# A change to a kernel

A Trainium2 kernel in raw Bass. Each change is traced through the code before it is run; then its result is given, and at the end why.

## The inputs

From the reference program:

~~~python
kernel_name = 'mk_seq_preln_d1_jaxref_r4_938cf9'
~~~

The reference program's inputs, by name, type and shape:

~~~text
L0_attn_hidden_states: float32 [8, 512, 512]
L0_attn_wq_a: float32 [384, 512]
L0_attn_q_norm_w: float32 [384]
L0_attn_wq_b: float32 [3072, 384]
L0_attn_wkv_a: float32 [192, 512]
L0_attn_kv_norm_w: float32 [128]
L0_attn_wkv_b: float32 [4096, 128]
L0_attn_wo: float32 [512, 2048]
L0_ffn_gate_w: float32 [512, 1536]
L0_ffn_up_w: float32 [512, 1536]
L0_ffn_down_w: float32 [1536, 512]
L0_ffn_gate_scale: float32 [1536]
L0_ffn_up_scale: float32 [1536]
L0_ffn_down_scale: float32 [512]
~~~

## The kernel

This version passes the check below. Parts that the changes do not touch are left out, as marked.

~~~python
from contextlib import ExitStack
import concourse.bass as bass
import numpy as np
from concourse import mybir
F32 = mybir.dt.float32
F16 = mybir.dt.float16
F8 = mybir.dt.float8e4
I32 = mybir.dt.int32
U16 = mybir.dt.uint16
ALU = mybir.AluOpType
ACT = mybir.ActivationFunctionType
AX_X = mybir.AxisListType.X
P = 128
B, S, H = 8, 512, 512
NH = 16
QL, KL = 384, 128
DN, DR, DV = 128, 64, 128
DQK = DN + DR
FF = 1536
NT = S // P
NK = H // P
NQ = QL // P
NF = FF // P
HR = DR // 2
EPS_LN = 1e-5
EPS_RMS = 1e-6
XS = 2.0**6
WS = 2.0**8
# ... lines 29 to 39 left out
NA = QL + KL + DR
# ... lines 41 to 51 left out
N_CT = NH + 1
CHUNK_ROT = 5
N_ROT = 2 * NT
N_ROT_FFN = 5
RSQRT_MAGIC = 0x5F3759DF
RSQRT_OPS = 12
RMS_N = RSQRT_OPS + 1
def build(nc, x, w_a, w_pe, w_nope, w_k, w_v, w_o, kv_norm_row, w_ffn, down_scale, consts, out):
    ctx = ExitStack()
    with ctx:
        def sb(name, shape, dt):
            return ctx.enter_context(nc.sbuf_tensor(name, shape, dt))
        def sem(name):
            return ctx.enter_context(nc.semaphore(name))
        WA = sb("WA", [P, 2, NK, QL + KL + DR], F16)
        WAB = sb("WAB", [P, 2, NH, QL], F16)
        WPE = sb("WPE", [P, 2, NQ, NH * DR], F16)
        WVO = sb("WVO", [P, NH, 2, H], F16)
        WFF = sb("WFF", [P, 3 * NK * FF], F16)
        W3 = WFF[:, :].rearrange("p (c w k f) -> p c w k f", c=NF, w=3, k=NK)
        WG, WU, WD = W3[:, :, 0], W3[:, :, 1], WFF[:, :].rearrange("p (c w d) -> p c w d", c=NF, w=3)[:, :, 2]
# ... lines 73 to 80 left out
        gsc, usc, ncol = const(NF), const(NF), const(NQ + 1)
        bn = sb("bn", [P, NT, 6], F32)
        mv = sb("mv", [P, NT, 2], F32)
# ... lines 84 to 95 left out
        arena = sb("arena", [P, ARENA_B // 4], F32)
        def carve(at, dt, *shape):
            size = {F32: 4, F16: 2, F8: 1, U16: 2}[dt]
            n = int(np.prod(shape))
            assert at % 4 == 0 and n * size % 4 == 0 and at + n * size <= ARENA_B, (at, shape)
            v = arena[:, at // 4:(at + n * size) // 4]
            if dt is not F32:
                v = v.bitcast(dt)
            if len(shape) == 1:
                return v
            names = "abcde"[:len(shape)]
            return v.rearrange(f"p ({' '.join(names)}) -> p {' '.join(names)}",
                               **{c: s for c, s in zip(names, shape)})
        at = [0]
# ... lines 110 to 116 left out
        PL = carve(o_pbuf + 16384, F16, 2, NT, S)
        XN2 = carve(o_pbuf, F32, NT, H)
# ... lines 119 to 143 left out
        QPE = carve(o_qpe, F16, NH, NT, 2 * DR)
# ... lines 145 to 147 left out
        o_pt = take(16384)
        PT = carve(o_pt, F16, 2, 2, NT, NT, P)
# ... lines 150 to 155 stand in the diff
        XR = carve(o_xr, F32, NT, H)
        XN = carve(o_xn, F32, NT, H)
        XT1 = carve(o_xn, F16, 2, NT, NK, P)
# ... lines 159 to 164 left out
        g_a = wff32[:, 0:NK * NA].rearrange("p (k n) -> p k n", k=NK)
# ... lines 166 to 181 left out
        bank = [ctx.enter_context(nc.psum_tensor(f"bank{i}", [P, 512], F32)) for i in range(4, 8)]
        SC = ctx.enter_context(nc.psum_tensor("scores", [P, 4, 512], F32))
        BQ, BC, BO, BT = bank
        OBANK = (BO, BT, BC, BO)
        OBANK_END = (BO, BT, BC, BQ)
        VBANK_END = ((BQ[:, :], BC[:, :]), (SC[:, 0], SC[:, 1]))
        RBANK = (BO[:, :], BT[:, :])
# ... lines 189 to 209 left out
        ld_x0 = [sem(f"ld_x0{t}") for t in range(NT)]
        ld_nope = [sem(f"ld_nope{q}") for q in range(4)]
        ld_o = [sem(f"ld_o{q}") for q in range(4)]
        class Chain:
            def __init__(self, eng, name, base):
                self.eng, self.sem, self.base, self.n = eng, s[name], base, 0
            def add(self, ins):
                self.n += 1
                ins.then_inc(self.sem, 1)
            def wait(self):
                self.eng.wait_ge(self.sem, self.base + self.n)
            def link(self, ins):
                self.add(ins)
                self.wait()
        def tile(t):
            return slice(t * P, (t + 1) * P)
# ... lines 226 to 234 left out
        def GBANK(c):
            return BO if c == 1 else BQ
        def UBANK(c):
# ... lines 238 to 264 stand in the diff
            sp.dma_start(g_pe[2], w_pe[:, 2]).then_inc(s["ld_pe"], 16)
            for q in range(4):
# ... lines 267 to 273 left out
            def rope_rows(i, par):
                if isinstance(i, int):
                    src = QPE[:, i].rearrange("p t d -> p (t d)")
                else:
                    src = QPE.rearrange("p h t d -> p (h t d)")[:, bass.ds(i * (NT * 2 * DR), NT * 2 * DR)]
                sp.sem_inc(s["turn"])
                sp.dma_start_transpose(Q1[:, par, :].rearrange("p (t q) -> p t q", t=NT), src).then_inc(q1_t[par], 16)
            def prob_rows_hi(g, par, half):
                two = slice(2 * half, 2 * half + 2)
# ... lines 283 to 286 left out
            def prob_rows_lo(g, par, half):
                two = slice(2 * half, 2 * half + 2)
# ... lines 289 to 305 left out
            def next_input(b):
# ... lines 307 to 310 left out
                for half in range(2):
                    two = slice(2 * half, 2 * half + 2)
                    sp.dma_start(XN[:, two], xb[bass.ds(b + 1, 1), :, two].rearrange("a p t d -> (a p) t d")).then_inc(
                        s["ld_x"], 16)
            def turn_input(b, p, stg):
                sp.wait_ge(s["xs"], (b + 1) * 2 * NT)
                for half in range(2):
                    two = slice(2 * half, 2 * half + 2)
# ... lines 319 to 321 left out
            def query_rows(a, half):
                two = slice(2 * half, 2 * half + 2)
# ... lines 324 to 338 left out
            def batch(b, last, first=False):
                base = b * NH
# ... lines 341 to 405 left out
        def _(pe):
            def absorbed_weights(m):
# ... lines 408 to 414 stand in the diff
                else:
                    pe.wait_ge(s["ab_cp"], (1, 6)[m - 10])
                dst = ab_step(m)[2]
                for i in range(4):
                    h = 4 * hq + i
                    r = pe.matmul(dst[:, tile(i)], lhsT=g_nope[:, h, tile(j)], rhs=g_k[:, h, :],
                                  start=True, stop=True)
                r.then_inc(s["ab_psum"], 1)
# ... lines 423 to 430 stand in the diff
                    pe.wait_ge(ld_o[h // 4], 16)
                pe.matmul(vo_step(h)[0], lhsT=g_v[:, h, :], rhs=g_o[:, h, :], start=True, stop=True).then_inc(s["vo_psum"], 1)
            def x_transposes(u, t, src):
                pe.wait_ge(s["xn"], u * NT + t + 1)
                for k in range(NK):
                    m = pe.transpose(SC[:, t, tile(k)], src[:, t, tile(k)], ident)
                m.then_inc(s["xtp"], 1)
            def latent(which, t, setup=False):
                xt = (lambda p, k: XT[:, p, k, tile(t)]) if setup else (lambda p, k: XT1[:, p, t, k, :])
                c0, c1 = (0, QL) if which == "q" else (QL, NA)
                dst = latent_banks(setup)[which][t][:, 0:c1 - c0]
# ... lines 442 to 444 left out
            def setup_latents():
                for t in range(NT):
# ... lines 447 to 452 stand in the diff
                half, t = n // NT, n % NT
                for j in range(NQ):
                    m = mul3(pe, dst, lambda p: QT[:, p, t, j, :],
                             lambda p: WPE[:, p, j, half * 512:(half + 1) * 512], j == 0, j == NQ - 1)
                m.then_inc(s["qpp"], 1)
            def setup_queries_and_keys():
                for m in range(8):
                    absorbed_weights(m)
                for n in range(NT):
# ... lines 462 to 473 stand in the diff
                absorb(1, 1)
                absorbed_weights(10)
            def rotated_ahead(a, n):
                if n == 0:
                    for half in range(2):
                        pe.wait_ge(qt_t[half], a * 32 + 32)
                elif n > 1:
                    pe.wait_ge(s["rot4"], a * N_ROT + n - 1)
                rotated(a, n, RBANK[n % 2])
# ... lines 483 to 492 left out
            def scores(b, pair, par):
# ... lines 494 to 496 left out
                for t in range(NT):
# ... lines 498 to 504 stand in the diff
                    pe.matmul(SC[:, t, :], lhsT=Q1[rows, par, tile(t)], rhs=KB[rows, :], start=True, stop=False)
                for t in range(NT):
                    dst = SC[:, t, :]
                    pe.matmul(dst, lhsT=Q1[:, par, tile(t)], rhs=KA[:, :], start=False, stop=False)
# ... lines 509 to 515 stand in the diff
                for j in range(NT):
                    pe.matmul(BC[:, :], lhsT=KV[:, 0, j, :], rhs=PT[:, par, 0, :, j, :], start=(j == 0), stop=False)
                    pe.matmul(BC[:, :], lhsT=KV[:, 1, j, :], rhs=PT[:, par, 0, :, j, :], start=False, stop=False)
# ... lines 519 to 526 stand in the diff
                    cols, two = slice(2 * half * P, 2 * half * P + 2 * P), slice(2 * half, 2 * half + 2)
                    for j in range(NT):
                        for m, (p, q) in enumerate(((0, 0), (1, 0), (0, 1))):
                            r = pe.matmul(dsts[half][:, cols], lhsT=KV[:, p, j, :], rhs=PT[:, par, q, two, j, :],
                                          start=(j == 0 and m == 0), stop=(j == NT - 1 and m == 2))
                    r.then_inc(s["ctp"], 1)
            def last_values(b):
# ... lines 534 to 542 stand in the diff
                        pe.wait_ge(s["ctl"], n)
                    pe.wait_ge(s["outr"], (b * NH + NH - 2) * NT + (t + 1 if k else 0))
                    mul3(pe, OBANK_END[t][:, :], lambda p: CT[:, p, tile(t)], lambda p: WVO[:, h, p, :], True,
                         True).then_inc(s["outp"], 1)
            def end_of_attention(b):
                final = NH // 2 - 1
                scores(b, final, 0)
                values(b, final - 1, 1)
                scores(b, final, 1)
# ... lines 552 to 560 stand in the diff
                    w = lambda p: WVO[:, h, p, :]
                else:
                    w = lambda p: WVO.rearrange("p h a n -> p (h a n)")[:, bass.ds(h * (2 * H) + p * H, H)]
                final = isinstance(h, int) and h == NH - 1
                n = b * N_CT + h + 1
                for t in range(NT):
# ... lines 567 to 572 left out
                    if t == 3:
                        pe.wait_ge(s["outr"], g * NT + 1)
                    mul3(pe, OBANK[t][:, :], lambda p: CT[:, p, tile(t)], w, True, True).then_inc(s["outp"], 1)
            def before(pair, par):
                return (pair, 0) if par else (pair - 1, 1)
            def head_step(b, pair, par, first=False, ahead=True, weights=False):
# ... lines 579 to 583 left out
                if weights and (pair * 2 + par + 2) % 4 == 0:
                    pe.wait_ge(s["ab_lo"], (pair * 2 + par + 2) // 4 * NQ)
# ... lines 586 to 589 left out
            def attention(b, last, first):
                base = b * NH
                pe.wait_ge(s["kt_t"], b * 32 + 32)
                if first:
                    scores(b, 0, 0)
                    absorbed_weights(11)
# ... lines 596 to 611 stand in the diff
                        head_step(b, i // 2, i % 2, weights=True)
# ... lines 613 to 624 left out
                lat = (b + 1) * (2 * NT)
                pe.wait_ge(s["xt1"], (b + 1) * 64)
                pe.wait_ge(s["qal"], base + NH)
# ... lines 628 to 636 left out
                ph = (base + NH - 1) * NT
                pe.wait_ge(s["ph"], ph + 1)
# ... lines 639 to 641 left out
                pe.wait_ge(s["ph"], ph + 2)
                latent("k", 1)
                pe.wait_ge(s["ph"], ph + 3)
                latent("q", 2)
                pe.wait_ge(s["lat"], lat + 2)
                latent("k", 2)
                pe.wait_ge(s["ph"], ph + 4)
                latent("q", 3)
                pe.wait_ge(s["outr"], ph + 2)
                latent("k", 3)
            def ffn(b, last, first):
                u = b + 1
# ... lines 654 to 675 stand in the diff
                        if c >= 2:
                            pe.wait_ge(s[freed], n if c > 2 else n - 1)
                        rounded(2 * c + (1 if freed == "gt" else 2))
                        for k in range(NK):
                            for p in range(2):
                                m = pe.matmul(dst[:, :], lhsT=w[:, c, k, :], rhs=XT[:, p, k, :],
                                              start=(k == 0 and p == 0), stop=(k == NK - 1 and p == 1))
                        m.then_inc(s["gu"], 1)
                def down(c):
# ... lines 685 to 687 left out
                    for t in range(NT):
                        for p in range(2):
                            m = pe.matmul(SC[:, t, :], lhsT=FU[:, c % 4, p, tile(t)], rhs=WD[:, c, :],
                                          start=(c == 0 and p == 0), stop=(c == NF - 1 and p == 1))
                        if c == NF - 1:
# ... lines 693 to 701 stand in the diff
                        if CHUNK_ROT <= c < CHUNK_ROT + N_ROT_FFN:
                            rotated_ahead(b + 1, c - CHUNK_ROT)
# ... lines 704 to 712 left out
                ffn(b, last, first)
# ... lines 714 to 720 stand in the diff
            batch(0, False, first=True)
            with pe.Fori(1, B - 1) as b:
# ... lines 723 to 725 left out
        def _(act):
            def absorbed_hi(m):
                act.wait_ge(s["ab_psum"], m + 1)
                _, _, src, dst, scale = ab_step(m)
                act.activation(dst(0), by_head(src), ACT.Copy, scale=scale).then_inc(s["w_hi"], 1)
            def absorbed_copy(m):
                act.wait_ge(s["ab_psum"], m + 1)
                _, _, src, _, scale = ab_step(m)
                act.activation(WST[m - N_AB_FIRST], src, ACT.Copy, scale=scale).then_inc(s["ab_cp"], 1)
            def output_hi(h):
                act.wait_ge(s["vo_psum"], h + 1)
                src, dst, scale = vo_step(h)
                act.activation(dst(0), src, ACT.Copy, scale=scale).then_inc(s["w_hi"], 1)
            def round_half(c):
                k, q = c % 2, f_set(c)
                if c == 0:
                    act.wait_ge(s["w_lo"], SETUP_N)
# ... lines 743 to 745 left out
                act.activation(f_b8[q], f_ring[q], ACT.Copy, scale=0.5, saturate=False).then_inc(s["f_b"], 1)
            def round_rest(c):
                k, q = c % 2, f_set(c)
                act.wait_ge(s["f_a"], c + 1)
                act.activation(WFF[:, c * FC:(c + 1) * FC], f_a8[q], ACT.Copy).then_inc(s["f_aw"], 1)
                act.wait_ge(s["f_b"], c + 1)
# ... lines 752 to 759 stand in the diff
            def latent(a, i, setup=False):
                which, t = latents_order(setup)[i]
                n, raw = (QL, QN[:, t, :]) if which == "q" else (KL, KRAW[:, t, :])
                src = latent_banks(setup)[which][t]
# ... lines 764 to 769 left out
                act.activation(raw, src[:, 0:QL if which == "q" else KL + DR], ACT.Copy).then_inc(s["lat"], 1)
# ... lines 771 to 783 left out
            def kpe_hi(a):
                act.wait_ge(s["kr"], a + 1)
                for half in range(2):
                    act.activation(KPN[:, :, half * DR:(half + 1) * DR], KR, ACT.Copy).then_inc(s["kph"], 1)
            def rot_hi(a, n):
                half, t = n // NT, n % NT
                act.wait_ge(s["rot"], a * 2 * N_ROT + 2 * n + 2)
                act.activation(QPE[:, half * 8:half * 8 + 8, t, DR * (t % 2):DR * (t % 2) + DR],
                               rot_buf(a, n).rearrange("p (h d) -> p h d", h=NH // 2), ACT.Copy).then_inc(s["qpeh"], 1)
            def rotation_weights_hi(j):
# ... lines 794 to 796 left out
                act.activation(WPE[:, 0, j, :], g_pe[j], ACT.Copy, scale=ncol[:, j:j + 1]).then_inc(s["w_hi"], 1)
            def setup_queries_and_keys():
                for i in range(NT):
                    latent(0, i, True)
                for j in range(2):
# ... lines 802 to 810 stand in the diff
                    queries_hi(0, t)
                absorbed_hi(1)
                absorbed_hi(2)
                for m in range(N_AB_FIRST, 8):
                    if m == 5:
                        act.wait_ge(s["w_lo"], N_A + N_PE)
# ... lines 817 to 827 left out
            def qa_hi(g, par):
                act.wait_ge(s["qap"], g + 1)
                act.activation(QA[:, par, 0, :], BQ[:, :], ACT.Copy, scale=QDOWN).then_inc(s["qah"], 1)
            def probs(g, par, first):
                for t in range(NT):
# ... lines 833 to 837 left out
                    act.activation(PH[:, par, t, :], SC[:, t, :], ACT.Exp, scale=EXP_SCALE,
                                   bias=shift[:, t:t + 1]).then_inc(s["ph"], 1)
# ... lines 840 to 849 left out
            def attention(b, last, first):
                base = b * NH
                if not first:
                    act.wait_ge(s["yo"], b * NT)
                probs(base, 0, True)
# ... lines 855 to 863 stand in the diff
                    probs(base + 1, 1, False)
                    rot_hi(b, N_ROT_FFN + 2)
# ... lines 866 to 892 left out
            def ffn(b, last, first):
# ... lines 894 to 928 left out
                if not last:
                    qa_hi((b + 1) * NH, 0)
                    qa_hi((b + 1) * NH + 1, 1)
            def batch(b, last, first=False):
# ... lines 933 to 945 stand in the diff
                batch(b, False)
            batch(B - 1, True)
        @block.vector
        def _(dve):
            def split_lo(dst, src, scale, hi):
                return dve.scalar_tensor_tensor(out=dst, in0=src, scalar=scale, in1=hi, op0=ALU.mult, op1=ALU.subtract)
            def weights_lo(n, src, dst, scale):
                dve.wait_ge(s["w_hi"], n + 1)
                split_lo(dst(1), src, scale, dst(0)).then_inc(s["w_lo"], 1)
# ... lines 955 to 971 left out
            def rsqrt(ch, v, n, eps, ops=range(RSQRT_OPS), at=0):
# ... lines 973 to 989 left out
            LN_N = 9 + RSQRT_OPS
            assert LN_N == 21
            def setup_stats():
                ch = Chain(dve, "ln_chain", 0)
                for t in range(NT):
                    dve.wait_ge(ld_x0[t], 16)
                    ch.add(dve.bn_stats(bn[:, t, :], XN[:, t, :]))
                ch.wait()
                ch.add(dve.memset(rs_t[:, 0:NT], 0.0))
                for t in range(NT):
                    ch.add(dve.bn_aggr(mv[:, t, :], bn[:, t, :]))
# ... lines 1001 to 1012 stand in the diff
            LN1_N = 22
            def next_norm(b, part):
# ... lines 1015 to 1021 left out
                if part < 2:
# ... lines 1023 to 1025 left out
                    ch.wait()
# ... lines 1027 to 1066 left out
            def rot_products(a, n, src):
                t = n % NT
                dve.wait_ge(s["qpp"], a * N_ROT + n + 1)
                if n >= 2:
                    dve.wait_ge(s["rot"], a * 2 * N_ROT + 2 * n - 2)
                pair = src.rearrange("p (h d two) -> p h d two", d=HR, two=2)
                for m, tab in enumerate((cosT, sinT)):
                    r = dve.tensor_tensor(
                        TRG[:, n % 2, m].rearrange("p (h d two) -> p h d two", d=HR, two=2), pair,
                        tab[:, t, :].unsqueeze(1).unsqueeze(3).broadcast_to((P, NH // 2, HR, 2)), ALU.mult)
                r.then_inc(s["rot4"], 1)
            def rot_lo(a, n):
                half, t = n // NT, n % NT
                heads = slice(half * 8, half * 8 + 8)
                dve.wait_ge(s["qpeh"], a * N_ROT + n + 1)
                hi, lo = (slice(DR * o, DR * o + DR) for o in (t % 2, 1 - t % 2))
                dve.tensor_tensor(QPE[:, heads, t, lo], rot_buf(a, n).rearrange("p (h d) -> p h d", h=NH // 2),
                                  QPE[:, heads, t, hi], ALU.subtract).then_inc(s["qpel"], 1)
            def output_lo(h):
                weights_lo(N_W + h, *vo_step(h))
# ... lines 1087 to 1092 stand in the diff
                setup_roots(1)
                rotation_weights_lo(0)
# ... lines 1095 to 1100 left out
                for m in range(N_AB_FIRST):
                    absorbed_lo(m)
# ... lines 1103 to 1109 stand in the diff
                rot_lo(0, 2)
                rot_lo(0, 3)
                cc.add(dve.scalar_tensor_tensor(out=usc, in0=usc, scalar=FS / (2 * XS * XS), in1=gsc, op0=ALU.mult,
                                                op1=ALU.mult))
                cc.wait()
                cc.link(dve.tensor_scalar(gsc, gsc, 0.5 / XS, None, ALU.mult))
                qa_lo(1, 1)
            def qa_lo(g, par):
                dve.wait_ge(s["qah"], g + 1)
                split_lo(QA[:, par, 1, :], BQ[:, :], QDOWN, QA[:, par, 0, :]).then_inc(s["qal"], 1)
            def maxima(g):
                for t in range(NT):
                    dve.wait_ge(s["sp"], NT * g + t + 1)
                    dve.tensor_reduce(mx[:, t:t + 1], SC[:, t, :], AX_X, ALU.max).then_inc(s["mxr"], 1)
                    dve.wait_ge(s["mxr"], NT * g + t + 1)
                    dve.tensor_scalar(shift[:, t:t + 1], mx[:, t:t + 1], -EXP_SCALE, LN_BOOST, ALU.mult,
                                      ALU.add).then_inc(s["shift"], 1)
            def sums_of_head(g, par):
                dve.wait_ge(s["ex"], NT * g + NT)
                dve.tensor_scalar(dsum[:], esum[:, par, :], KS * VS * CS, None, ALU.mult).then_inc(s["den"], 1)
                dve.wait_ge(s["den"], g + 1)
                dve.reciprocal(rden[:], dsum[:]).then_inc(s["rden"], 1)
            def context(n, cols, src=BC):
                dve.wait_ge(s["ctp"], n + 1)
                dve.tensor_scalar(CT[:, 0, cols], src[:, cols], CS, None, ALU.mult).then_inc(s["cth"], 1)
                dve.wait_ge(s["cth"], n + 1)
                split_lo(CT[:, 1, cols], src[:, cols], CS, CT[:, 0, cols]).then_inc(s["ctl"], 1)
            def add_out(g, t, banks=OBANK):
                if t == 0:
                    dve.wait_ge(s["rden"], g + 1)
                dve.wait_ge(s["outp"], g * NT + t + 1)
                dve.scalar_tensor_tensor(out=XR[:, t, :], in0=banks[t][:, :], scalar=rden[:, t:t + 1],
                                         in1=XR[:, t, :], op0=ALU.mult, op1=ALU.add).then_inc(s["outr"], 1)
# ... lines 1143 to 1167 left out
                    join_chunk(chunk)
            def attention(b, last, first):
# ... lines 1170 to 1187 stand in the diff
                    head_step(1, b, 1)
                    for n in range(N_ROT_FFN + 1, N_ROT):
                        rot_lo(b, n)
                start = 4 if first else 3
                for i in range(2, NH - 2 if last else NH):
# ... lines 1193 to 1214 stand in the diff
                    join_chunk(chunk_of(NH - 1))
                for half in range(2):
# ... lines 1217 to 1223 stand in the diff
                ch.add(dve.memset(rs_t[:, 0:NT], 0.0))
                for t in range(NT):
                    ch.add(dve.bn_aggr(mv[:, t, :], bn[:, t, :]))
                ch.wait()
# ... lines 1228 to 1234 stand in the diff
                    dve.wait_ge(s["th"], n + 1)
                    dve.scalar_tensor_tensor(out=GT[:, par, :], in0=TH[:, par, :], scalar=1.0, in1=GBANK(c)[:, :],
                                             op0=ALU.add, op1=ALU.mult).then_inc(s["gt"], 1)
                    dve.wait_ge(s["gt"], n + 1)
                    dve.wait_ge(s["gu"], 2 * n + 2)
# ... lines 1240 to 1273 left out
                if last:
                    for t in range(2, NT):
                        dve.wait_ge(s["yt"], b * NT + t + 1)
                        dve.tensor_tensor(XR[:, t, :], XR[:, t, :], YT[:, t], ALU.add).then_inc(s["yv"], 1)
                if not last:
# ... lines 1279 to 1297 stand in the diff
                batch(b, False)
            batch(B - 1, True)
        @block.gpsimd
# ... lines 1301 to 1307 stand in the diff
                pool.tensor_tensor(rq[:, :, 0], by_cos[:, :, 0], by_sin[:, :, 1], ALU.subtract).then_inc(s["rot"], 1)
                pool.tensor_tensor(rq[:, :, 1], by_sin[:, :, 0], by_cos[:, :, 1], ALU.add).then_inc(s["rot"], 1)
            def keys_rotate(a):
                pool.wait_ge(s["lat"], NT if isinstance(a, int) and a == 0 else (a + 1) * 2 * NT)
# ... lines 1312 to 1316 left out
                kc.wait()
# ... lines 1318 to 1320 left out
                kc.wait()
# ... lines 1322 to 1327 left out
            def head(g, par):
                for half in range(2):
                    if isinstance(g, int) and g == 0 and half == 1:
                        pool.wait_ge(s["ab_psum"], N_AB)
                    two = slice(2 * half, 2 * half + 2)
# ... lines 1333 to 1341 left out
            def absorbed_halves(m):
                pool.wait_ge(s["ab_cp"], m - N_AB_FIRST + 1)
                _, _, _, dst, _ = ab_step(m)
                pool.tensor_copy(dst(0), by_head(WST[m - N_AB_FIRST])).then_inc(s["ab_hi"], 1)
                pool.wait_ge(s["ab_hi"], m - N_AB_FIRST + 1)
                pool.tensor_tensor(dst(1), by_head(WST[m - N_AB_FIRST]), dst(0), ALU.subtract).then_inc(s["ab_lo"], 1)
            def next_norm(b, t, stg):
# ... lines 1349 to 1356 left out
                pool.tensor_copy(stg[:, 0, t, :], XN[:, t, :]).then_inc(s["xs"], 1)
                pool.wait_ge(s["xs"], n + 1)
                pool.tensor_tensor(stg[:, 1, t, :], XN[:, t, :], stg[:, 0, t, :], ALU.subtract).then_inc(s["xs"], 1)
            def attention(b, last, first):
                base = b * NH
                if not first:
                    rotate(b, N_ROT_FFN)
                start = 7
                stg = STG_FIRST if first else STG
# ... lines 1366 to 1376 stand in the diff
                    if first and 1 <= i <= NC_HEADS:
                        join_chunk(chunk_of(i))
# ... lines 1379 to 1426 left out
def kernel(**inputs):
# ... lines 1428 to 1431 left out
    def add(name, a):
        a = np.ascontiguousarray(a)
        arrays[name] = a
        args.append(nc.dram_tensor(name, a.shape, mybir.dt.from_np(a.dtype), kind="ExternalInput").ap())
# ... lines 1436 to 1448 left out
    gu = [rows(w[n]).reshape(P, NK, NF, P).transpose(0, 2, 1, 3).reshape(P, NF, 1, NK * P) for n in ("gate_w", "up_w")]
# ... lines 1450 to 1452 left out
    cols = [w[n].reshape(-1, P).T for n in ("gate_scale", "up_scale", "q_norm_w", "kv_norm_w")]
# ... lines 1454 to 1458 left out
~~~

## The check

Each version is built for the chip and then run in the instruction-level simulator with its race detector on. The run must end, and the outputs must be finite and agree with the reference within bounds. A version can fail by a data race, a semaphore race, a deadlock, NaN or inf, wrong values, a read of memory that it has not written, or a refusal by the build. The simulator fills memory that was never written with NaN and refuses most reads of bytes that still belong to an earlier tile.

## Change 1, to the kernel above

~~~diff
--- before.py
+++ after.py
@@ -150,6 +150,7 @@
         TRG = carve(o_pt + 8192, F32, 2, 2, S)
         QHL = carve(o_pt + 8192, F16, 2, NT, QL)
         ROT_FFN = carve(o_pt, F32, 2, S)
+        ROT_SETUP = carve(o_pt, F32, NT, S)
         ROT_HEADS = carve(o_xt, F32, 2, S)
         WST8 = carve(o_xr, F32, 8, S)
         XT = carve(o_xt, F16, 2, NK, S)
@@ -238,27 +239,30 @@
             return BT if c == 1 else BC
         def rot_buf(a, n):
             first = isinstance(a, int) and a == 0
-            if n < (NT if first else N_ROT_FFN):
+            if first and n < NT:
+                return ROT_SETUP[:, n]
+            if not first and n < N_ROT_FFN:
                 return ROT_FFN[:, n % 2]
             return (ROT_FIRST if first else ROT_HEADS)[:, n % 2]
         block = ctx.enter_context(nc.Block())
-        N_A, N_PE, N_AB, N_AB_FIRST = NK, NQ, NH // 4 * NQ, NQ
+        N_A, N_PE, N_AB, N_AB_FIRST = 2 * NK, NQ, NH // 4 * NQ, NQ
         N_W = N_A + N_PE + N_AB_FIRST
         SETUP_N = N_W + N_VO_SETUP
         def ab_step(m):
             hq, j = m // NQ, m % NQ
-            dst = (BQ[:, :], BT[:, :], BC[:, :], BO[:, :], SC[:, 0], SC[:, 1], SC[:, 2], BQ[:, :], BT[:, :], BC[:, :],
+            dst = (BQ[:, :], BT[:, :], BC[:, :], BO[:, :], SC[:, 0], SC[:, 1], SC[:, 2], SC[:, 3], BT[:, :], BC[:, :],
                    BO[:, :], BT[:, :])[m]
             return hq, j, dst, lambda p: WAB[:, p, 4 * hq:4 * hq + 4, tile(j)], ncol[:, j:j + 1]
         def by_head(v):
             return v.rearrange("p (h n) -> p h n", h=4)
         def vo_step(h):
-            return (BC if h == 0 else BT)[:, :], lambda p: WVO[:, h, p, :], ncol[:, NQ:NQ + 1]
+            return (BC if h < 2 else BT)[:, :], lambda p: WVO[:, h, p, :], ncol[:, NQ:NQ + 1]
         @block.sync
         def _(sp):
-            for t in (0, 2):
+            for t in range(NT):
                 sp.dma_start(XN[:, t], x[0, tile(t)]).then_inc(ld_x0[t], 16)
             sp.dma_start(cst[:], consts).then_inc(s["ld_const"], 16)
+            sp.dma_start(g_a, w_a).then_inc(s["ld_a"], 16)
             sp.dma_start(g_kn, kv_norm_row.broadcast_to((P, KL))).then_inc(s["ld_k"], 16)
             sp.dma_start(g_k, w_k).then_inc(s["ld_k"], 16)
             sp.dma_start(g_pe01, w_pe[:, 0:2]).then_inc(s["ld_pe"], 16)
@@ -408,7 +412,7 @@
                 hq, j = ab_step(m)[:2]
                 if j == 0:
                     pe.wait_ge(ld_nope[hq], 16)
-                if m < 7:
+                if m < 8:
                     pe.wait_ge(s["lat"], m + 1)
                 elif m < 10:
                     pe.wait_ge(s["w_lo"], N_A + N_PE + m - 6)
@@ -423,8 +427,10 @@
             def output_weights(h):
                 if h == 0:
                     pe.wait_ge(s["ld_v"], 16)
-                if h <= 1:
-                    pe.wait_ge(s["ab_cp"], 7 + 2 * h)
+                if h == 0:
+                    pe.wait_ge(s["ab_cp"], 7)
+                if h == 1:
+                    pe.wait_ge(s["w_lo"], N_W + 1)
                 if h > 1:
                     pe.wait_ge(s["outr"], (h - 2) * NT + 2)
                 if h % 4 == 0:
@@ -447,6 +453,7 @@
                     pe.wait_ge(s["xth"], t + 1)
                     pe.wait_ge(s["xtl"], t + 1)
                     latent("k", t, True)
+                pe.wait_ge(s["w_lo"], N_A)
                 for t in range(NT):
                     latent("q", t, True)
             def rotated(a, n, dst):
@@ -462,12 +469,10 @@
                     if n % 2 == 0:
                         pe.wait_ge(qt_t[n // 2], 32)
                     if n == 0:
-                        pe.wait_ge(s["lat"], 2 * NT)
-                    else:
-                        pe.wait_ge(s["ab_cp"], n + 1)
-                    rotated(0, n, SC[:, (n + 3) % NT, :])
+                        pe.wait_ge(s["w_lo"], N_A + N_PE)
+                    pe.wait_ge(s["ab_cp"], n + 2)
+                    rotated(0, n, SC[:, n, :])
                 pe.wait_ge(s["w_lo"], N_W)
-                pe.wait_ge(s["ab_cp"], 5)
                 absorb(0, 0)
                 absorbed_weights(8)
                 absorbed_weights(9)
@@ -498,7 +503,7 @@
                     if not (isinstance(pair, int) and pair == 0 and par == 0):
                         pe.wait_ge(s["ph"], g * NT + (t - NT + 1))
                     elif isinstance(b, int) and b == 0:
-                        pe.wait_ge(s["rot4"], (t + 1) % NT + 1)
+                        pe.wait_ge(s["rot4"], t + 1)
                     else:
                         pe.wait_ge(s["yt"], b * NT + (t - NT + 1))
                     rows = slice(DR * (t % 2), DR * (t % 2) + DR)
@@ -509,7 +514,9 @@
                     mul3(pe, dst, lambda p: QA[:, par, p, tile(t)], lambda p: KT[:, p, :], False, True).then_inc(s["sp"], 1)
             def values(b, pair, par):
                 g, n = b * NH + pair * 2 + par, b * N_CT + pair * 2 + par
-                if not (isinstance(g, int) and g == 0):
+                if isinstance(g, int) and g == 0:
+                    pe.wait_ge(s["w_lo"], SETUP_N)
+                else:
                     pe.wait_ge(s["outr"], g * NT)
                 for half in range(2):
                     pe.wait_ge(p_t[par][half], (b * (NH // 2) + pair + 1) * 32)
@@ -519,8 +526,8 @@
                     m = pe.matmul(BC[:, :], lhsT=KV[:, 0, j, :], rhs=PT[:, par, 1, :, j, :], start=False,
                                   stop=(j == NT - 1))
                 m.then_inc(s["ctp"], 1)
-            def values_by_halves(b, par, dsts, ready=()):
-                for half in range(2):
+            def values_by_halves(b, par, dsts, ready=(), halves=range(2)):
+                for half in halves:
                     pe.wait_ge(p_t[par][half], (b + 1) * (NH // 2) * 32)
                     if half < len(ready):
                         pe.wait_ge(*ready[half])
@@ -534,9 +541,9 @@
                 pe.wait_ge(s["outr"], (b * NH + NH - 1) * NT)
                 values_by_halves(b, 1, (BC, BQ), ((s["outr"], (b * NH + NH - 1) * NT),
                                                   (s["lat"], (b + 1) * (2 * NT) + 2)))
-            def end_project_out(b, k):
+            def end_project_out(b, k, half):
                 h = NH - 2 + k
-                for t in range(NT):
+                for t in (2 * half, 2 * half + 1):
                     if t % 2 == 0:
                         n = b * N_CT + NH - 2 + 2 * k + t // 2 + 1
                         pe.wait_ge(s["cth"], n)
@@ -552,9 +559,13 @@
                 project_out(b, final - 1, 1)
                 ph = (b * NH + NH - 1) * NT
                 values_by_halves(b, 0, VBANK_END[0], ((s["qal"], b * NH + NH), (s["outr"], (b * NH + NH - 2) * NT - 1)))
-                end_project_out(b, 0)
-                values_by_halves(b, 1, VBANK_END[1], ((s["ph"], ph + 1), (s["ph"], ph + 2)))
-                end_project_out(b, 1)
+                last = ((s["ph"], ph + 1), (s["ph"], ph + 2))
+                end_project_out(b, 0, 0)
+                values_by_halves(b, 1, VBANK_END[1], last, (0,))
+                end_project_out(b, 0, 1)
+                end_project_out(b, 1, 0)
+                values_by_halves(b, 1, VBANK_END[1], last, (1,))
+                end_project_out(b, 1, 1)
             def project_out(b, pair, par):
                 g, h = b * NH + pair * 2 + par, pair * 2 + par
                 if isinstance(h, int):
@@ -596,16 +607,17 @@
                     output_weights(0)
                     pe.wait_ge(s["ab_cp"], 8)
                     rotated_ahead(b, NT)
-                    output_weights(1)
                     absorb(2, base + 2)
-                    pe.wait_ge(s["w_lo"], SETUP_N)
+                    pe.wait_ge(s["ab_cp"], 9)
                     rotated_ahead(b, N_ROT_FFN)
                 else:
                     rotated_ahead(b, N_ROT_FFN)
                     scores(b, 0, 0)
                     absorb(2, base + 2)
-                for n in range(N_ROT_FFN + 1, N_ROT):
-                    rotated_ahead(b, n)
+                rotated_ahead(b, N_ROT_FFN + 1)
+                if first:
+                    output_weights(1)
+                rotated_ahead(b, N_ROT_FFN + 2)
                 head_step(b, 0, 1)
                 if first:
                     for i in range(2, NH - 2):
@@ -654,22 +666,18 @@
                 def rounded(n):
                     if first:
                         pe.wait_ge(s["f_free"], n)
-                for t in range(NT):
-                    if not last:
-                        pe.wait_ge(s["lat"], (b + 1) * (2 * NT) + (3, 4, 5, 7)[t])
-                    x_transposes(u, t, XN2)
-                def first_gate_up():
-                    for c0, c1 in ((0, 2 * P), (2 * P, S)):
-                        pe.wait_ge(s["xth"], u * NT + c1 // P)
-                        pe.wait_ge(s["xtl"], u * NT + c1 // P)
-                        rounded(2)
-                        for w, dst in ((WG, BQ), (WU, BC)):
-                            for k in range(NK):
-                                for p in range(2):
-                                    m = pe.matmul(dst[:, c0:c1], lhsT=w[:, 0, k, :], rhs=XT[:, p, k, c0:c1],
-                                                  start=(k == 0 and p == 0), stop=(k == NK - 1 and p == 1))
-                            if c0:
-                                m.then_inc(s["gu"], 1)
+                def half_gate_up(half, c):
+                    c0, c1 = 2 * half * P, 2 * half * P + 2 * P
+                    pe.wait_ge(s["xth"], u * NT + c1 // P)
+                    pe.wait_ge(s["xtl"], u * NT + c1 // P)
+                    rounded(2)
+                    for w, dst in ((WG, GBANK(c)), (WU, UBANK(c))):
+                        for k in range(NK):
+                            for p in range(2):
+                                m = pe.matmul(dst[:, c0:c1], lhsT=w[:, c, k, :], rhs=XT[:, p, k, c0:c1],
+                                              start=(k == 0 and p == 0), stop=(k == NK - 1 and p == 1))
+                        if half:
+                            m.then_inc(s["gu"], 1)
                 def gate_up(c):
                     n = b * NF + c
                     for w, dst, freed in ((WG, GBANK(c), "gt"), (WU, UBANK(c), "ft")):
@@ -693,9 +701,32 @@
                             m.then_inc(s["dn"], 1)
                     if c < NF - 1:
                         m.then_inc(s["dn"], 1)
-                first_gate_up()
+                def keep_warm(n, dst):
+                    for _ in range(n):
+                        pe.matmul(dst, lhsT=WG[:, 0, 0, :], rhs=WD[:, 0, :], start=True, stop=True)
+                if last:
+                    pe.wait_ge(s["ph"], B * NH * NT)
+                    keep_warm(9, SC[:, 2])
+                    for t in range(2):
+                        x_transposes(u, t, XN2)
+                    keep_warm(7, SC[:, 3])
+                    half_gate_up(0, 1)
+                    pe.wait_ge(s["outr"], B * NH * NT)
+                    half_gate_up(0, 0)
+                    for t in range(2, NT):
+                        x_transposes(u, t, XN2)
+                    keep_warm(6, SC[:, 0])
+                    half_gate_up(1, 0)
+                    half_gate_up(1, 1)
+                else:
+                    for t in range(NT):
+                        pe.wait_ge(s["lat"], (b + 1) * (2 * NT) + (3, 4, 5, 7)[t])
+                        x_transposes(u, t, XN2)
+                    half_gate_up(0, 0)
+                    half_gate_up(1, 0)
                 for c in range(1, NF):
-                    gate_up(c)
+                    if c > 1 or not last:
+                        gate_up(c)
                     if c >= 2:
                         down(c - 2)
                     if not last:
@@ -714,7 +745,7 @@
             pe.wait_ge(s["ld_const"], 16)
             for t in range(NT):
                 x_transposes(0, t, XN)
-            pe.wait_ge(s["w_lo"], N_A)
+            pe.wait_ge(s["w_lo"], NK)
             setup_latents()
             pe.wait_ge(s["k_scaled"], 1)
             setup_queries_and_keys()
@@ -752,8 +783,10 @@
                 if c >= 2:
                     act.wait_ge(s["f_free"], c - 1)
                 act.activation(f_b16[k], f_b8[q], ACT.Copy, scale=2.0).then_inc(s["f_bw"], 1)
-            def x_hi(u):
-                for t in range(NT):
+            def down_weights_hi(k, cols):
+                act.activation(WA[:, 0, k, cols], g_a[:, k, cols], ACT.Copy, scale=WS).then_inc(s["w_hi"], 1)
+            def x_hi(u, tiles=range(NT)):
+                for t in tiles:
                     act.wait_ge(s["xtp"], u * NT + t + 1)
                     act.activation(XT[:, 0, :, tile(t)], SC[:, t, :].rearrange("p (k n) -> p k n", k=NK), ACT.Copy,
                                    scale=XS).then_inc(s["xth"], 1)
@@ -802,9 +835,9 @@
                     rotation_weights_hi(j)
                     latent(0, NT + j, True)
                 kv_hi(0)
-                kpe_hi(0)
                 latent(0, NT + 2, True)
                 latent(0, NT + 3, True)
+                kpe_hi(0)
                 rotation_weights_hi(2)
                 absorbed_hi(0)
                 for t in range(NT):
@@ -855,9 +888,10 @@
                 if first:
                     absorbed_copy(11)
                     output_hi(0)
+                qa_hi(base + 2, 0)
+                if first:
                     rot_hi(0, NT)
                     output_hi(1)
-                qa_hi(base + 2, 0)
                 rot_hi(b, N_ROT_FFN)
                 if first:
                     rot_hi(b, N_ROT_FFN + 1)
@@ -933,13 +967,12 @@
                 attention(b, last, first)
                 x_hi(b + 1)
                 ffn(b, last, first)
-            for t in (1, 3):
-                act.dma_start(XN[:, t], x[0, tile(t)]).then_inc(ld_x0[t], 16)
-            act.dma_start(g_a, w_a).then_inc(s["ld_a"], 16)
             act.wait_ge(s["ld_a"], 16)
-            for k in range(N_A):
-                act.activation(WA[:, 0, k, :], g_a[:, k, :], ACT.Copy, scale=WS).then_inc(s["w_hi"], 1)
-            x_hi(0)
+            for k in range(NK):
+                down_weights_hi(k, slice(QL, NA))
+            for t in range(NT):
+                x_hi(0, (t,))
+                down_weights_hi(t, slice(0, QL))
             setup_queries_and_keys()
             batch(0, False, first=True)
             with act.Fori(1, B - 1) as b:
@@ -1001,12 +1034,12 @@
                 ch.wait()
                 rsqrt(ch, mv[:, :, 1], NT, EPS_LN)
                 assert ch.n == LN_N
-            def layer_norm(dst, src, u):
-                for t in range(NT):
+            def layer_norm(dst, src, tiles=range(NT)):
+                for t in tiles:
                     dve.tensor_scalar(dst[:, t, :], src[:, t, :], mv[:, t, 0:1], rs_y[:, t:t + 1], ALU.subtract,
                                       ALU.mult).then_inc(s["xn"], 1)
-            def x_lo(u):
-                for t in range(NT):
+            def x_lo(u, tiles=range(NT)):
+                for t in tiles:
                     dve.wait_ge(s["xth"], u * NT + t + 1)
                     split_lo(XT[:, 1, :, tile(t)], SC[:, t, :].rearrange("p (k n) -> p k n", k=NK), XS,
                              XT[:, 0, :, tile(t)]).then_inc(s["xtl"], 1)
@@ -1087,6 +1120,8 @@
             def absorbed_lo(m):
                 _, _, src, dst, scale = ab_step(m)
                 weights_lo(N_A + N_PE + m, by_head(src), dst, scale)
+            def down_weights_lo(n, k, cols):
+                weights_lo(n, g_a[:, k, cols], lambda p: WA[:, p, k, cols], WS)
             def rotation_weights_lo(j):
                 weights_lo(N_A + j, g_pe[j], lambda p: WPE[:, p, j, :], ncol[:, j:j + 1])
             def setup_queries_and_keys():
@@ -1103,7 +1138,7 @@
                 for half in range(2):
                     dve.wait_ge(qt_t[half], 32)
                 for n in range(NT):
-                    rot_products(0, n, SC[:, (n + 3) % NT, :])
+                    rot_products(0, n, SC[:, n, :])
                 rot_lo(0, 0)
                 rot_lo(0, 1)
                 qa_lo(0, 0)
@@ -1170,18 +1205,22 @@
                 base = b * NH
                 if first:
                     maxima(base)
+                    rot_products(0, NT, RBANK[0])
                     output_lo(0)
-                    rot_products(0, NT, RBANK[0])
+                    qa_lo(base + 2, 0)
+                    rot_products(b, N_ROT_FFN, RBANK[N_ROT_FFN % 2])
+                    rot_lo(0, NT)
+                    rot_products(b, N_ROT_FFN + 1, RBANK[(N_ROT_FFN + 1) % 2])
                     output_lo(1)
-                    rot_lo(0, NT)
-                    rot_products(b, N_ROT_FFN, RBANK[N_ROT_FFN % 2])
+                    rot_products(b, N_ROT_FFN + 2, RBANK[N_ROT_FFN % 2])
+                    rot_lo(b, N_ROT_FFN)
                 else:
                     rot_products(b, N_ROT_FFN, RBANK[N_ROT_FFN % 2])
                     maxima(base)
-                qa_lo(base + 2, 0)
-                rot_products(b, N_ROT_FFN + 1, RBANK[(N_ROT_FFN + 1) % 2])
-                rot_lo(b, N_ROT_FFN)
-                rot_products(b, N_ROT_FFN + 2, RBANK[N_ROT_FFN % 2])
+                    qa_lo(base + 2, 0)
+                    rot_products(b, N_ROT_FFN + 1, RBANK[(N_ROT_FFN + 1) % 2])
+                    rot_lo(b, N_ROT_FFN)
+                    rot_products(b, N_ROT_FFN + 2, RBANK[N_ROT_FFN % 2])
                 if first:
                     head_step(1, b, 1, chunk=chunk_of(1), rot=N_ROT_FFN + 1)
                 else:
@@ -1193,22 +1232,57 @@
                     part = i - start if 0 <= i - start < 4 and not last else None
                     head_step(i, b, i % 2, ahead=i < NH - 2, chunk=chunk_of(i) if first else None, part=part,
                               weights=first, rot=N_ROT_FFN + 2 if first and i == 2 else None)
-            def last_of_attention(b, last, first):
+            def end_of_attention(b):
+                g, u, n = b * NH + NH - 1, b + 1, b * N_CT + NH - 1
+                cols = [slice(2 * half * P, 2 * half * P + 2 * P) for half in range(2)]
+                ch = Chain(dve, "ln_chain", u * LN_N)
+                def residual(t):
+                    add_out(g, t, OBANK_END)
+                def stats(t):
+                    dve.wait_ge(s["outr"], g * NT + t + 1)
+                    ch.add(dve.bn_stats(bn[:, t, :], XR[:, t, :]))
+                def norm(half):
+                    two = (2 * half, 2 * half + 1)
+                    ch.wait()
+                    for t in two:
+                        ch.add(dve.bn_aggr(mv[:, t, :], bn[:, t, :]))
+                    ch.wait()
+                    rsqrt(ch, mv[:, two[0]:two[1] + 1, 1], 2, EPS_LN, at=two[0])
+                    if half == 0:
+                        dve.wait_ge(s["pl"], (b + 1) * 2 * NH)
+                    layer_norm(XN2, XR, two)
+                maxima(g - 1)
+                sums_of_head(g - 2, 1)
+                context(n - 2, slice(0, S))
+                maxima(g)
+                for t in range(NT):
+                    add_out(g - 2, t)
+                sums_of_head(g - 1, 0)
+                for half in range(2):
+                    context(n - 1 + half, cols[half], VBANK_END[0][half])
+                for t in range(2):
+                    add_out(g - 1, t, OBANK_END)
+                context(n + 1, cols[0], VBANK_END[1][0])
+                for t in range(2, NT):
+                    add_out(g - 1, t, OBANK_END)
+                sums_of_head(g, 1)
+                residual(0)
+                residual(1)
+                stats(0)
+                context(n + 2, cols[1], VBANK_END[1][1])
+                stats(1)
+                norm(0)
+                residual(2)
+                residual(3)
+                x_lo(u, (0,))
+                stats(2)
+                x_lo(u, (1,))
+                stats(3)
+                norm(1)
+                x_lo(u, (2, 3))
+            def last_of_attention(b, first):
                 g, u = b * NH + NH - 1, b + 1
-                banks, vbanks, n = OBANK, (BC, BQ), b * N_CT + NH - 1
-                if last:
-                    maxima(g - 1)
-                    sums_of_head(g - 2, 1)
-                    context(n - 2, slice(0, S))
-                    maxima(g)
-                    for t in range(NT):
-                        add_out(g - 2, t)
-                    sums_of_head(g - 1, 0)
-                    for half in range(2):
-                        context(n - 1 + half, slice(2 * half * P, 2 * half * P + 2 * P), VBANK_END[0][half])
-                    banks, vbanks, n = OBANK_END, VBANK_END[1], n + 1
-                    for t in range(NT):
-                        add_out(g - 1, t, banks)
+                vbanks, n = (BC, BQ), b * N_CT + NH - 1
                 sums_of_head(g, 1)
                 if first:
                     clip_chunk(chunk_of(NH - 1))
@@ -1217,7 +1291,7 @@
                     context(n + half, slice(2 * half * P, 2 * half * P + 2 * P), vbanks[half])
                 ch = Chain(dve, "ln_chain", u * LN_N)
                 for t in range(NT):
-                    add_out(g, t, banks)
+                    add_out(g, t)
                     dve.wait_ge(s["outr"], g * NT + t + 1)
                     ch.add(dve.bn_stats(bn[:, t, :], XR[:, t, :]))
                 ch.wait()
@@ -1228,7 +1302,8 @@
                 rsqrt(ch, mv[:, :, 1], NT, EPS_LN)
                 assert ch.n == LN_N
                 dve.wait_ge(s["pl"], (b + 1) * 2 * NH)
-                layer_norm(XN2, XR, u)
+                layer_norm(XN2, XR)
+                x_lo(u)
             def ffn(b, last, first):
                 def tile_step(c):
                     n, par = b * NF + c, c % 2
@@ -1279,19 +1354,23 @@
                     qa_lo((b + 1) * NH + 1, 1)
             def batch(b, last, first=False):
                 attention(b, last, first)
-                last_of_attention(b, last, first)
-                x_lo(b + 1)
+                if last:
+                    end_of_attention(b)
+                else:
+                    last_of_attention(b, first)
                 ffn(b, last, first)
             setup_stats()
-            layer_norm(XN, XN, 0)
+            layer_norm(XN, XN)
+            for k in range(NK):
+                down_weights_lo(k, k, slice(QL, NA))
+            x_lo(0)
+            for k in range(NK):
+                down_weights_lo(NK + k, k, slice(0, QL))
             dve.wait_ge(s["ld_const"], 16)
             cc = Chain(dve, "c_cols", 0)
             cc.add(dve.tensor_scalar(ncol[:, 0:NQ], ncol[:, 0:NQ], WS, None, ALU.mult))
             cc.add(dve.tensor_scalar(ncol[:, NQ:NQ + 1], ncol[:, NQ:NQ + 1], VS, None, ALU.mult))
             cc.wait()
-            for k in range(N_A):
-                weights_lo(k, g_a[:, k, :], lambda p, k=k: WA[:, p, k, :], WS)
-            x_lo(0)
             setup_queries_and_keys()
             batch(0, False, first=True)
             with dve.Fori(1, B - 1) as b:
@@ -1301,7 +1380,7 @@
         def _(pool):
             def rotate(a, n):
                 pool.wait_ge(s["rot4"], a * N_ROT + n + 1)
-                if n >= 2:
+                if n >= 2 and not (isinstance(a, int) and a == 0 and n < NT + 2):
                     pool.wait_ge(s["qpel"], a * N_ROT + n - 1)
                 rq = rot_buf(a, n).rearrange("p (n two) -> p n two", two=2)
                 by_cos, by_sin = (TRG[:, n % 2, m].rearrange("p (n two) -> p n two", two=2) for m in range(2))
@@ -1366,11 +1445,14 @@
                 for i in range(NH):
                     head(base + i, i % 2)
                     if first and i == 1:
-                        absorbed_halves(11)
+                        for m in range(9, N_AB):
+                            absorbed_halves(m)
                     if first and i == 0:
-                        for n in range(NT, N_ROT):
-                            absorbed_halves(n + 3)
+                        rotate(b, NT)
+                        absorbed_halves(7)
+                        for n in range(NT + 1, N_ROT):
                             rotate(b, n)
+                        absorbed_halves(8)
                     elif i == 0:
                         for n in range(N_ROT_FFN + 1, N_ROT):
                             rotate(b, n)
~~~

### Trace

1. Hunks in order.
- ROT_SETUP: 4·512·4 = 8192 B at o_pt. `rot_buf` sends batch 0, n<4 to it. N_A becomes 8. ab_step m=7 moves BQ→SC3. vo_step h=1 moves BT→BC.
- SP issues all x loads and g_a.
- PE: waits on lat, ab_cp and w_lo; setup queries go to SC[n]; the score wait on rot4 changes; `values` gains a wait; the last batch is split into halves; output_weights(1) moves; keep_warm is added.
- ACT: down weights split into key and query columns, kpe_hi later, qa_hi earlier, DMAs removed.
- DVE: matching splits, a new end_of_attention without the rs_t memset, reordered rotations.
- Pool: the qpel wait is waived for n<6, absorbed_halves reordered.

2. Space. ROT_SETUP ends at o_pt+8192, exactly where TRG begins, and TRG's 8192 B end at 16384, the size taken. PT parity 0 shares the first half and comes later: the last reader of ROT_SETUP is rot_lo(0,3), ahead of maxima(0) in DVE's stream, and the probabilities need `shift`. The waits of prob_rows_hi are left out.

3. Loads. ld_x0[t] is still incremented once per t, by SP. ld_a is incremented by SP, and ACT still waits for 16. No increment went with the removed ACT DMAs.

4. Down weights. w_hi on ACT: 4 key-column pieces, then 4 query pieces interleaved with x_hi, giving 8. DVE: n=0..3 wait for w_hi 1..4, then x_lo(0), then n=4..7 wait for 5..8. Can PE read WA too early? `pe.wait_ge(s["w_lo"], NK)` = 4 covers QL:NA for the k latents, and `pe.wait_ge(s["w_lo"], N_A)` = 8 precedes the q latents. ACT's x_hi(t) needs only xtp, so there is no cycle.

5. N_A constants. N_A+N_PE = 11 and N_W = 14. rotation_weights_lo uses n=8..10 and absorbed_lo n=11..13, in ACT's order. m=8 waits for w_lo 13, so m=1 (BT) has been read; m=9 waits for 14, so m=2 (BC) has been read. Both hold.

6. SC in setup. m=7 to SC3 waits for lat 8, all latents copied. Queries: n=0 to SC0 held m=4, and ab_cp 2 covers m=3,4; n=3 to SC3 held m=7, and ab_cp 5 covers it. rot_products reads SC[:, n]. scores(0,0) writes SC[t] after rot4 ≥ t+1. absorb(0,0) into BQ lost its ab_cp 5 wait, but BQ now held only m=0, covered by w_lo 14.

7. BC and BT in batch 0. output_weights(0) to BC waits for ab_cp 7 (m=9). output_weights(1) to BC waits for w_lo 15, which is output_lo(0). values(0) to BC waits for SETUP_N. rotated_ahead(5) to BT waits for ab_cp 9 (m=11), rotated_ahead(4) to BO for ab_cp 8 (m=10). n=6 waits for rot4 5 and n=7 for rot4 6, the previous reader of each bank.

8. Is there a cycle in that prologue?
- PE: scores, m=11, vo0, r4, absorb, r5, r6, vo1, r7.
- DVE: maxima, p4, lo0, qa_lo, p5, rot_lo4, p6, lo1, p7, rot_lo5.
- ACT: probs0, copy11, hi0, qa_hi, rot_hi4, hi1, rot_hi5, rot_hi6, probs1.
- Pool: head0, rotate4, halves7, rotate5, 6, 7.

Pool head0 needs ab_psum 12, met by m=11. rot_hi4 needs rot 10, from rotate4. rot_lo4 needs qpeh 5; p6 needs rot 10; hi1 needs vo1, which needs r6's rot4 5 = p4. rotate6 needs rot4 7 = p6 and qpel 5 = rot_lo4; p7 needs rot 12 = rotate5; rotate7 needs qpel 6 = rot_lo5, which needs rot_hi5. Every edge points backwards, so the order drains.

9. Dropped qpel waits. n=2,3 own separate ROT_SETUP slots. n=4,5 are the first users of the two ROT_FIRST slots. n=6 waits for qpel 5, when slot 0 is read out. ROT_FIRST's placement is left out.

10. absorbed_halves. Sequence 7, 8, then 9, 10, 11 keeps the ab_lo numbering. Heads using hq=3 wait for ab_lo 9, reached after Pool's head 1. SP's XR load lines are left out; nothing printed makes Pool's head 1 wait for it.

11. Last batch contexts, relative to 17b. DVE runs 13, then 14, 15 (head 14), 16, 17 (head 15). PE waits in end_project_out are 15, 16, 17, 18. Is CT overwritten early? context 16 on cols 0 follows add_out(g-1,0..1), whose outp waits prove PE read tiles 0,1; context 17 follows tiles 2,3. PE issues value half 0 before tiles 2,3 of head 14, and half 1 after tiles 0,1 of head 15, matching DVE's demands. BC and BQ are overwritten only after ctl 16. BO and BT are reused after outr +1, +2.

12. Last FFN. keep_warm to SC2 and SC3 follows ph = B·NH·NT, so all exp reads are over. Transposes 0,1 to SC0, SC1 wait for xn, issued after contexts 16,17. half_gate_up(0,1) uses BO, BT, read by residuals 0,1 before xn. half_gate_up(0,0) waits for outr of all four before BQ, BC. keep_warm to SC0 follows xtl 2. The second half's start flag clears has_written bits over the bank, not data (the Trainium skill, PSUM page), and the first half's sums are finished. gu rises for c=0 and then c=1, and gate_up(1) is skipped. WG and WD hold loaded weights; the 128 by 512 shape fits one bank.

13. DVE halves. stats(0), stats(1), then bn_aggr on the same tiles; rsqrt with n=2 at 0 and at 2; layer_norm of each half follows. Does rsqrt need rs_t to be zero? `ch.add(dve.memset(rs_t[:, 0:NT], 0.0))` stands before the call in setup and in the middle batches but not here. The body of rsqrt is left out, so its use of rs_t is not visible. The bytes are at least initialised from earlier calls, so NaN from unwritten memory is excluded. This stays an open risk of wrong values. ln_chain increments differ from LN_N, but no printed later wait depends on them.

14. kpe_hi after the q latents: the Pool key rotation waits only for lat NT, so it has no dependence back on the later position.

15. Weighing. Bank hand-overs, counts and orders close on printed lines. The riskiest new access is half_gate_up(0,0) into BQ and BC, closed by `pe.wait_ge(s["outr"], B * NH * NT)`. The missing memset is the one doubt, and would show as wrong values. The forecast is a pass, with moderate confidence.

Verdict before the run: it passes the check (chance of passing: 64 in 100).

### Result

The version passed the check. It also gave the right result on a Trainium2 chip.

## Why change 1 passed

A near version failed with a data race:

~~~text
RaceCondition: Single-core race (core 0)
WRITE(arena) without proper synchronization with prior op WRITE(arena) that updates p_t00 to 16, but this WRITE only waited on p_t00 >= 0. The prior op is SDMA packets on HWDGE queue of SP (qSPDynamicHW) engines 0,1,2,3,4,5,6,7,8,9,10,11,12,13,14,15 (#30 on engine 0).
Prior Instruction I-104 :  SP DmaTransposeAnt out=[dt.float16@arena_set+46336:[[54528, 128], [128, 8], [1, 128]]] in=[dt.float16@arena_set+4096:[[54528, 128], [1, 1024]]] tile_src_rows=16 tile_src_cols=128  update:S[p_t00]+=16
[cut]
~~~

From that version to this one:

~~~diff
--- before.py
+++ after.py
@@ -242,5 +242,5 @@
             if first and n < NT:
                 return ROT_SETUP[:, n]
-            if n < N_ROT_FFN:
+            if not first and n < N_ROT_FFN:
                 return ROT_FFN[:, n % 2]
             return (ROT_FIRST if first else ROT_HEADS)[:, n % 2]
~~~

The easiest place to break is the buffer of the rotation n = 4 in batch 0. `rot_buf` now tests `if first and n < NT:` and then `if not first and n < N_ROT_FFN:`. N_ROT_FFN is 5 and NT is 4, so n = 4 of batch 0 fails both tests and lands in slot 0 of ROT_FIRST. Its placement is not printed.

The near version drops `not first`. Then n = 4 gets `ROT_FFN[:, 0]`, the first 2048 bytes at `o_pt`. The first half of PT for parity 0, part 0, is 2·4·128 fp16 values, also 2048 bytes from `o_pt`. Pool runs `rotate(b, NT)` after `head(base + i, i % 2)` for i = 0, while the transposes of head 0 fill PT, and `rotate` waits on rot4, never on p_t. The message shows this: a `DmaTransposeAnt` of 8 by 128 fp16 per partition that updates p_t00, and a later write that waited only on `p_t00 >= 0`. That write is likely Pool's; its instruction is cut.

Later batches may use ROT_FFN for n = 4, because it is rotated in the preceding FFN phase. The old test, `n < (NT if first else N_ROT_FFN)`, protected batch 0 equally. The deciding rule, that a write overlapping the write of an SP DMA needs a wait between the two, comes from the message; the overlap comes from the code.

The trace in hindsight. The forecast was right. The nearest step is 9, which puts n = 4 and 5 in ROT_FIRST; with step 2's overlap of `o_pt` and PT it covers the spot, yet neither quotes the `not first` test nor says what n = 4 at `o_pt` would hit.

Step 14 is false in "waits only for lat NT": the printed `keys_rotate` also has `kc.wait()` twice, and its middle is left out.

Step 6's "BQ now held only m=0" rests on unprinted `latent_banks`; steps 2, 9, 10 and 13 also lean on left-out lines. The pass settles for the test inputs that the missing rs_t memset of step 13 does no harm, and leaves no reported race from ROT_FIRST's placement or Pool's head 1.

To carry over. When a change splits the branch that picks a scratch buffer aliased with another, evaluate it for the first index past each bound in each batch kind, and check which owner of the shared bytes is live when that index runs.
